# A change to a kernel

A Trainium2 kernel in raw Bass. Each change is traced through the code before it is run; then its result is given, and at the end why.

## The inputs

From the reference program:

~~~python
kernel_name = 'mk_seq_preln_d2_jaxref_r8_b5bab5'
~~~

The reference program's inputs, by name, type and shape:

~~~text
L0_attn_seq: float32 [2, 1024, 128]
L0_attn_ln_g: float32 [128]
L0_attn_ln_b: float32 [128]
L0_attn_in_proj_w: float32 [512, 128]
L0_attn_conv_w: float32 [256, 4]
L0_attn_conv_b: float32 [256]
L0_attn_x_proj_w: float32 [40, 256]
L0_attn_dt_proj_w: float32 [256, 8]
L0_attn_dt_proj_b: float32 [256]
L0_attn_A_log: float32 [256, 16]
L0_attn_D: float32 [256]
L0_attn_out_proj_w: float32 [128, 256]
L0_attn_res_scale: float32 []
L0_ffn_gate_W: float32 [128, 8]
L0_ffn_gate_b: float32 [8]
L0_ffn_W1: float32 [8, 128, 256]
L0_ffn_b1: float32 [8, 256]
L0_ffn_W2: float32 [8, 256, 128]
L0_ffn_b2: float32 [8, 128]
L0_ffn_ln_gamma: float32 [128]
L0_ffn_ln_beta: float32 [128]
L1_attn_Wq: float32 [6, 128, 128]
L1_attn_Wk: float32 [6, 128, 128]
L1_attn_bq: float32 [6, 128]
L1_attn_bk: float32 [6, 128]
L1_attn_ln1_w: float32 [6, 128]
L1_attn_ln1_b: float32 [6, 128]
L1_attn_ln2_w: float32 [6, 128]
L1_attn_ln2_b: float32 [6, 128]
L1_attn_ln3_w: float32 [6, 128]
L1_attn_ln3_b: float32 [6, 128]
L1_attn_W1: float32 [6, 512, 128]
L1_attn_b1: float32 [6, 512]
L1_attn_W2: float32 [6, 128, 512]
L1_attn_b2: float32 [6, 128]
L1_ffn_w_gate: float32 [352, 128]
L1_ffn_w_up: float32 [352, 128]
L1_ffn_w_down: float32 [128, 352]
~~~

## The kernel

This version passes the check below. Parts that the changes do not touch are left out, as marked.

~~~python
from contextlib import ExitStack
import concourse.bass as bass
from concourse import mybir
F32 = mybir.dt.float32
BF16 = mybir.dt.bfloat16
ALU = mybir.AluOpType
ACT = mybir.ActivationFunctionType
AX = mybir.AxisListType
T, D, NT = 2048, 128, 16
B, L, RT = 2, 1024, 8
NL, NHEAD, DH = 6, 16, 8
SPLIT = 9 * DH
EPS = 1e-5
ISD = float(1.0 / (8.0 ** 0.5))
WCOLS = 256 + 512 + 512 + 7 * 128 + 6
class Stream:
    def __init__(self, sems, name):
        self.sems, self.name, self.ops, self.seen = sems, name, [], {}
    def wait(self, *marks):
        for m in marks:
            if m is not None and self.seen.get(m[0], 0) < m[1]:
                self.seen[m[0]] = m[1]
                sem, v = self.sems.get(m[0]), m[1]
                self.ops.append([lambda e, sem=sem, v=v: e.wait_ge(sem, v), None, 0])
    def do(self, fn):
        self.ops.append([fn, None, 0])
    def sig(self, fn, name, by=1):
        sem = self.sems.get(name)
        mark = self.sems.bump(name, by)
        self.ops.append([lambda e: fn(e).then_inc(sem, by), name, 1])
        self.last = mark
        return mark
    def link(self, fn):
        m = self.sig(fn, self.name + "_chain")
        self.wait(m)
        return m
    def play(self, e):
        for op in self.ops:
            op[0](e)
class Sems:
    def __init__(self, nc, ctx):
        self.nc, self.ctx, self.made, self.count = nc, ctx, {}, {}
    def get(self, name):
        if name not in self.made:
            self.made[name] = self.ctx.enter_context(self.nc.semaphore("s_" + name))
            self.count[name] = 0
        return self.made[name]
    def bump(self, name, by):
        self.count[name] += by
        return (name, self.count[name])
POOLW = 320
LAG, LAGP = 2, 3
def build(nc, io):
    ctx = ExitStack()
    with ctx:
        sems = Sems(nc, ctx)
        PE, ACTE, DVE, POOL, SP = (Stream(sems, n) for n in ("pe", "act", "dve", "pool", "sp"))
        streams = (PE, ACTE, DVE, POOL, SP)
        def sbuf(c, name, shape, dt=F32):
            return c.enter_context(nc.sbuf_tensor(name, shape, dt))
        bank = [ctx.enter_context(nc.psum_tensor(f"bank{i}", [128, 1024], F32)) for i in range(4)]
        def pb(i):
            return bank[i // 2][:, (i % 2) * 512:(i % 2) * 512 + 512]
        def load(dst, src, name, *after):
            SP.wait(*after)
            return SP.sig(lambda e: e.dma_start(dst, src), name, 16)
        def fence(*dmas):
            marks = list(dmas)
            for s in (ACTE, DVE, POOL, PE):
                if s is PE:
                    PE.wait(*marks)
                marks.append(s.sig(FENCE[s.name], "fence_" + s.name))
            for s in streams:
                s.wait(*marks)
        X = sbuf(ctx, "X", [128, NT, D])
        ident = sbuf(ctx, "ident", [128, 128])
# ... lines 77 to 83 left out
        FENCE = {
# ... lines 85 to 95 left out
        CO = io["cols"]
        def c_(name, a=0, n=None):
            o, w = CO[name]
            n = w if n is None else n
            return cst[:, o + a:o + a + n]
        def layernorm(src, dst, n, c, tag, after):
            st = sbuf(c, tag + "_st", [128, n, 6])
            mv = sbuf(c, tag + "_mv", [128, n, 2])
            va = sbuf(c, tag + "_va", [128, n])
            rs = sbuf(c, tag + "_rs", [128, n])
            nb = sbuf(c, tag + "_nb", [128, n])
            out, rstd = [None] * n, {}
            def stats(q):
                w = slice(4 * q, 4 * q + 4)
                for i in range(4 * q, 4 * q + 4):
                    DVE.wait(*(after[i] if isinstance(after, dict) else after))
                    m = DVE.sig(lambda e, i=i: nc.vector.bn_stats(st[:, i, :], src[:, i, :]), "bn")
                DVE.wait(m)
                for i in range(4 * q, 4 * q + 4):
                    m = DVE.sig(lambda e, i=i: nc.vector.bn_aggr(mv[:, i, :], st[:, i, :]), "bn")
                DVE.wait(m)
                v = DVE.sig(lambda e: nc.vector.tensor_scalar(va[:, w], mv[:, w, 1], EPS, None, ALU.add), "ln_var")
                POOL.wait(v)
                rstd[q] = POOL.sig(lambda e: nc.gpsimd.tensor_tensor(rs[:, w], va[:, w], mhalf[:, 0:4], ALU.pow), "ln_rstd")
            def apply(q):
                w = slice(4 * q, 4 * q + 4)
                DVE.wait(rstd[q])
                m = DVE.sig(lambda e: nc.vector.scalar_tensor_tensor(nb[:, w], mv[:, w, 0], -1.0, rs[:, w], ALU.mult, ALU.mult), "ln_nb")
                ACTE.wait(m)
                for i in range(4 * q, 4 * q + 4):
                    if i % 2 == 0:
                        out[i] = DVE.sig(lambda e, i=i: nc.vector.tensor_scalar(
                            dst[:, i, :], src[:, i, :], mv[:, i, 0:1], rs[:, i:i + 1], ALU.subtract, ALU.mult), "ln_out")
                    else:
                        out[i] = ACTE.sig(lambda e, i=i: nc.scalar.activation(
                            dst[:, i, :], src[:, i, :], ACT.Identity, bias=nb[:, i:i + 1], scale=rs[:, i:i + 1]), "ln_out_act")
            for q in range(n // 4 + 1):
                if q < n // 4:
                    stats(q)
                if q:
                    apply(q - 1)
            DVE.wait(out[-1], out[-2])
            return out
        def transpose_all(src, done, banks, evac):
            outs = []
            for j in range(4):
                k = banks[j % len(banks)]
                if j >= len(banks):
                    PE.wait(outs[j - len(banks)])
                for t in range(4):
                    i = 4 * j + t
                    PE.wait(done[i])
                    f = lambda e, i=i, k=k, t=t: nc.tensor.transpose(pb(k)[:, t * 128:t * 128 + 128], src[:, i, :], ident[:, :])
                    m = PE.sig(f, "tr") if t == 3 else PE.do(f)
                outs.append(evac(j, pb(k), m))
            return outs
        pa = ExitStack()
        Z = sbuf(pa, "Z", [128, 2, T])
        XS = sbuf(pa, "XS", [128, 2, T])
        DT = sbuf(pa, "DT", [128, 2, T])
        U = sbuf(pa, "U", [128, 2, T])
# ... lines 157 to 161 left out
        SQ = sbuf(pa, "SQ", [128, RT, D])
        XI = sbuf(pa, "XI", [128, 2, 3 + L])
        T1 = sbuf(pa, "T1", [128, 2, L])
        T2 = sbuf(pa, "T2", [128, 2, L])
        MB = sbuf(pa, "MB", [96, 512], BF16)
        NB = 3
# ... lines 168 to 173 left out
        XNA = T1[:, 0, :].rearrange("p (n d) -> p n d", n=RT)
        XT = T2[:, 0, :]
        DR = XI[0:8, 0, 0:L]
        V, A_, G = nc.vector, nc.scalar, nc.gpsimd
        m_wa = load(wa[:, :], io["wa"], "ld_wa")
        m_ow = load(ow[:, :, :], io["ow"].rearrange("p (c d) -> p c d", c=2), "ld_ow")
        WAO = io["wa_cols"]
        def w_(name, a=0, n=None):
            o, w = WAO[name]
            n = w if n is None else n
            return wa[:, o + a:o + a + n]
# ... lines 185 to 189 left out
            def take():
                k = banks[turn[0] % len(banks)]
                turn[0] += 1
                PE.wait(m_bank.get(k))
                return k
# ... lines 195 to 335 left out
        def aside(n):
            for _ in range(n):
                for x in list(side):
                    try:
                        next(x)
                    except StopIteration:
                        side.remove(x)
        ACTE.wait(m_cst)
        m_A = ACTE.sig(lambda e: A_.activation(Aneg[:, :], c_("A_log"), ACT.Exp), "Aexp")
        DVE.wait(m_A, m_wa)
        m_A = DVE.sig(lambda e: V.tensor_scalar(Aneg[:, :], Aneg[:, :], -1.0, None, ALU.mult), "Aneg")
        m_sel = DVE.sig(lambda e: V.tensor_copy(sel[0:96, :, :], w_("e3")[0:96, :].unsqueeze(2).to_broadcast([96, 32, 128])), "sel")
        m_sel0 = DVE.sig(lambda e: V.memset(sel[96:128, :, :].bitcast(F32), 0.0), "sel")
        m_bc0 = DVE.sig(lambda e: V.memset(BC3[96:128, :].bitcast(F32), 0.0), "sel")
        for _ in prelude(0, [4, 5, 6, 7], [m_x], []):
            pass
        side.append(prelude(1, [6, 7], [m_x], m_ready[0]))
        PE.wait(m_sel, m_sel0, m_bc0)
        ACTE.wait(m_A)
        def ysum(g, c):
            PE.wait(m_mulC[g, c])
            k = (2 * g + c) % NB
            if g % 16 == 0:
                PE.wait(m_y2[g // 16 - 1, c] if g else None)
            for half in range(2):
                f = lambda e, half=half: nc.tensor.matmul(
                    bank[c][:, half * 512:half * 512 + 512], ident[:, :], hC[:, k, half * 512:half * 512 + 512],
                    start=(g % 16 == 0), stop=(g % 16 == 15))
                m = PE.sig(f, "ysum") if half else PE.do(f)
            m_y[g, c] = m
        def spread(g, row, dst, old, name):
            b = g // 16
            PE.wait(m_bcb[0])
            for half in range(2):
                sl = slice(b * L + half * 512, b * L + half * 512 + 512)
                f = lambda e, half=half, sl=sl: nc.tensor.matmul(
                    bank[2][:, half * 512:half * 512 + 512], sel[:, row, :], BC3[:, sl], start=True, stop=True)
                m = PE.sig(f, "bcast") if half else PE.do(f)
            ACTE.wait(m, *old)
            m_bcb[0] = ACTE.sig(lambda e: A_.activation(dst, bank[2][:, :], ACT.Copy), name)
            return m_bcb[0]
        def rows_b(g):
            m_bs[g] = spread(g, g % 16, Bs[:, g % 2, :], [m_db.get((g - 2, 0)), m_db.get((g - 2, 1))], "b_rows")
        def mul_c(g, c):
            k = (2 * g + c) % NB
            DVE.wait(m_scan[g, c], m_cs[g], m_y.get(divmod(2 * g + c - NB, 2)))
            m_mulC[g, c] = DVE.sig(lambda e: V.tensor_tensor(hC[:, k, :], Cs[:, g % 2, :], hs[:, c, :], ALU.mult), "mulC")
        for b in range(2):
            if b:
                side.append(finish(0))
            PE.wait(*m_ready[b])
            ACTE.wait(*m_ready[b])
            tok = slice(b * L, b * L + L)
            if b == 0:
                rows_b(0)
            for s in range(16):
# ... lines 392 to 398 left out
                if s < 15:
                    rows_b(g + 1)
                if (g - 2, 1) in m_mulC and (g - 2, 1) not in m_y:
                    ysum(g - 2, 1)
                m_cs[g] = spread(g, 16 + s, Cs[:, g % 2, :], [m_mulC.get((g - 2, 0)), m_mulC.get((g - 2, 1))], "c_rows")
                if g:
                    ysum(g - 1, 0)
                for c in range(2):
# ... lines 407 to 412 left out
                    m_scan[g, c] = DVE.sig(lambda e, k=k, c=c: V.tensor_tensor_scan(
                        hs[:, c, :], dA[:, k, :], dB[:, k, :], 0.0, ALU.mult, ALU.add), "scan")
                    if c == 0 and g:
                        mul_c(g - 1, 1)
                        if s == 0:
                            ysum(g - 1, 1)
                    if c:
                        mul_c(g, 0)
                if g == 31:
                    mul_c(g, 1)
                    ysum(g - 1, 1)
                aside(2 if b == 0 else 1)
            if b == 0:
                while side:
                    aside(1)
                PE.wait(*m_ready[1])
                rows_b(16)
        for c in range(2):
            ysum(31, c)
        while side:
            aside(1)
        for _ in finish(1):
            pass
        fence()
        pa.close()
        free = {}
        pm = ExitStack()
        W1 = sbuf(pm, "W1", [128, 8, 256])
        W2 = sbuf(pm, "W2", [128, 8, 2, 128])
        gw = sbuf(pm, "gw", [128, 8])
        mb = sbuf(pm, "mb", [128, 8 + 256])
        b2e = sbuf(pm, "b2e", [8, 128])
        m_w = load(W1[:, :, :], io["moe_w1"].rearrange("e d h -> d e h"), "ld_w1")
        m_w = load(W2[:, :, :, :], io["moe_w2"].rearrange("e (c p) d -> p (e c) d", p=128).rearrange("p (e c) d -> p e c d", c=2), "ld_w2")
        m_gw = load(gw[:, :], io["gate_w"], "ld_gw")
        m_b2e = load(b2e[:, :], io["moe_b2"], "ld_b2e")
        m_mb = load(mb[:, :], io["moe_bc"], "ld_mb")
        PE.wait(("ld_w1", 16), m_w, m_gw, m_b2e)
        DVE.wait(m_mb)
        POOL.wait(m_mb)
        R = sbuf(pm, "R", [128, NT, D])
        RTr = sbuf(pm, "RTr", [128, T])
        m_r = layernorm(X, R, NT, pm, "ln2", [])
        def evac_plain(dst, name):
            def evac(j, p, m):
                ACTE.wait(m)
                return ACTE.sig(lambda e: nc.scalar.activation(dst[:, j * 512:j * 512 + 512], p, ACT.Copy), name)
            return evac
        m_rt = transpose_all(R, m_r, [0, 1], evac_plain(RTr, "rt"))
        for i in range(NT):
            PE.wait(m_rt[i // 4])
            f = lambda e, i=i: nc.tensor.matmul(pb(2)[:, i * 8:i * 8 + 8], RTr[:, i * 128:i * 128 + 128], gw[:, :], start=True, stop=True)
            m = PE.sig(f, "gate") if i == NT - 1 else PE.do(f)
        GL, GM, G2 = (sbuf(pm, n, [128, NT, 8]) for n in ("GL", "GM", "G2"))
        OH = [sbuf(pm, "OH0", [128, NT, 8]), sbuf(pm, "OH1", [128, NT, 8])]
        VT = sbuf(pm, "VT", [128, 2, NT])
        kk = sbuf(pm, "kk", [128, NT])
        def bc8(a):
            return a.unsqueeze(2).to_broadcast([128, NT, 8])
        def rep(a):
            return a.unsqueeze(1).to_broadcast([128, NT, 8])
        gate_b, order8 = mb[:, 0:8], c_("order8")
        DVE.wait(m)
        DVE.link(lambda e: V.tensor_tensor(GL[:, :, :], pb(2)[:, 0:128].rearrange("p (n e) -> p n e", e=8), rep(gate_b), ALU.add))
        DVE.link(lambda e: V.tensor_reduce(kk[:, :], GL[:, :, :], AX.X, ALU.max))
        m = DVE.link(lambda e: V.tensor_tensor(GL[:, :, :], GL[:, :, :], bc8(kk[:, :]), ALU.subtract))
        ACTE.wait(m)
        m = ACTE.sig(lambda e: nc.scalar.activation(GL[:, :, :], GL[:, :, :], ACT.Exp), "gate_exp")
        DVE.wait(m)
        DVE.link(lambda e: V.tensor_reduce(kk[:, :], GL[:, :, :], AX.X, ALU.add))
        DVE.link(lambda e: V.reciprocal(kk[:, :], kk[:, :]))
        DVE.link(lambda e: V.tensor_tensor(GL[:, :, :], GL[:, :, :], bc8(kk[:, :]), ALU.mult))
        for i in range(2):
            v = VT[:, i, :]
            DVE.link(lambda e, v=v: V.tensor_reduce(v, GL[:, :, :], AX.X, ALU.max))
            DVE.link(lambda e, v=v: V.tensor_tensor(GM[:, :, :], GL[:, :, :], bc8(v), ALU.is_equal))
            DVE.link(lambda e: V.tensor_tensor(GM[:, :, :], GM[:, :, :], rep(order8), ALU.mult))
            DVE.link(lambda e: V.tensor_reduce(kk[:, :], GM[:, :, :], AX.X, ALU.max))
            m_oh = DVE.link(lambda e, i=i: V.tensor_tensor(OH[i][:, :, :], GM[:, :, :], bc8(kk[:, :]), ALU.is_equal))
            if i == 0:
                DVE.link(lambda e: V.scalar_tensor_tensor(GL[:, :, :], OH[0][:, :, :], -4.0, GL[:, :, :], ALU.mult, ALU.add))
        EO = [sbuf(pm, "EO0", [128, NT, D]), sbuf(pm, "EO1", [128, NT, D])]
        OT = sbuf(pm, "OT", [8, T])
        HS = sbuf(pm, "HS", [128, 3, 2, 512])
        BO = sbuf(pm, "BO", [128, NT, D])
        BT = sbuf(pm, "BT", [128, T])
        m_eo = {}
        for i in range(2):
            src = RTr if i == 0 else BT
            for j in range(4):
                for t in range(4):
                    PE.wait(m_oh, m_eo.get(("init", i - 1, 3)), m_rt[1], m_rt[3])
                    f = lambda e, i=i, j=j, t=t: nc.tensor.transpose(pb(j)[0:8, t * 128:t * 128 + 128], OH[i][:, 4 * j + t, :], ident[:, :])
                    m = PE.sig(f, "oht") if t == 3 else PE.do(f)
                ACTE.wait(m)
                m_ot = ACTE.sig(lambda e, j=j: nc.scalar.activation(OT[:, j * 512:j * 512 + 512], pb(j)[0:8, :], ACT.Copy), "oht_out")
            for j in range(4):
                PE.wait(m_ot)
                for t in range(4):
                    f = lambda e, j=j, t=t: nc.tensor.matmul(pb(j)[:, t * 128:t * 128 + 128],
                                                             OT[:, (4 * j + t) * 128:(4 * j + t) * 128 + 128], b2e[:, :], start=True, stop=True)
                    m = PE.sig(f, "b2init") if t == 3 else PE.do(f)
                ACTE.wait(m)
                m_eo["init", i, j] = ACTE.sig(lambda e, i=i, j=j: nc.scalar.activation(
                    EO[i][:, 4 * j:4 * j + 4, :], pb(j).rearrange("p (n d) -> p n d", n=4), ACT.Copy), "eo_init")
            PE.wait(m_eo["init", i, 3])
            DVE.wait(m_eo["init", i, 3])
            units = [(e_, j) for e_ in range(8) for j in range(4)]
            m_hs, m_o, m_acc = {}, {}, {}
            for n in range(len(units) + 1):
                if n < len(units):
                    ex, j = units[n]
                    for hc in range(2):
                        k = 2 * (n % 2) + hc
                        PE.wait(m_hs.get((n - 2, hc)))
                        if i == 1 and n < 4:
                            PE.wait(m_bt[j])
                        m = PE.sig(lambda e, k=k, ex=ex, hc=hc, j=j, src=src: nc.tensor.matmul(
                            pb(k), W1[:, ex, hc * 128:hc * 128 + 128], src[:, j * 512:j * 512 + 512], start=True, stop=True), "moe_up")
                        ACTE.wait(m, m_o.get(n - 3))
                        m_hs[n, hc] = ACTE.sig(lambda e, k=k, ex=ex, hc=hc, n=n: nc.scalar.activation(
                            HS[:, n % 3, hc, :], pb(k), ACT.Relu, bias=c_("moe_b1", ex * 2 + hc, 1)), "moe_relu")
                if n > 0:
                    q = n - 1
                    ex, j = units[q]
                    k = 4 + q % 2
                    PE.wait(m_hs[q, 0], m_hs[q, 1], m_acc.get(q - 2))
                    for t in range(4):
                        for hc in range(2):
                            f = lambda e, k=k, ex=ex, hc=hc, q=q, t=t: nc.tensor.matmul(
                                pb(k)[:, t * 128:t * 128 + 128], HS[:, q % 3, hc, t * 128:t * 128 + 128], W2[:, ex, hc, :],
                                start=(hc == 0), stop=(hc == 1))
                            m = PE.sig(f, "moe_down") if (t, hc) == (3, 1) else PE.do(f)
                    m_o[q] = m
                    DVE.wait(m, m_acc.get(q - 4))
                    for t in range(4):
                        f = lambda e, k=k, ex=ex, t=t, j=j, i=i: V.scalar_tensor_tensor(
                            EO[i][:, 4 * j + t, :], pb(k)[:, t * 128:t * 128 + 128], OH[i][:, 4 * j + t, ex:ex + 1],
                            EO[i][:, 4 * j + t, :], ALU.mult, ALU.add)
                        m = DVE.sig(f, "moe_acc") if t == 3 else DVE.do(f)
                    m_acc[q] = m
            DVE.wait(m_acc[31])
            if i == 0:
                m_bo = DVE.link(lambda e: V.scalar_tensor_tensor(BO[:, :, :], EO[0][:, :, :], 0.5, R[:, :, :], ALU.mult, ALU.add))
                PE.wait(m_hs[31, 1])
                m_bt = transpose_all(BO, [m_bo] * NT, [6, 7], evac_plain(BT, "bt"))
        for t in range(NT):
            DVE.link(lambda e, t=t: V.scalar_tensor_tensor(R[:, t, :], EO[0][:, t, :], VT[:, 0, t:t + 1], R[:, t, :], ALU.mult, ALU.add))
            DVE.link(lambda e, t=t: V.scalar_tensor_tensor(R[:, t, :], EO[1][:, t, :], VT[:, 1, t:t + 1], R[:, t, :], ALU.mult, ALU.add))
        m_ln = layernorm(R, BO, NT, pm, "ln3", [])
        gam = mb[:, 8:136].unsqueeze(1).to_broadcast([128, NT, 128])
        bet = mb[:, 136:264].unsqueeze(1).to_broadcast([128, NT, 128])
        DVE.link(lambda e: V.tensor_tensor(BO[:, :, :], BO[:, :, :], gam, ALU.mult))
        DVE.link(lambda e: V.tensor_tensor(BO[:, :, :], BO[:, :, :], bet, ALU.add))
        DVE.link(lambda e: V.tensor_tensor(X[:, :, :], X[:, :, :], BO[:, :, :], ALU.add))
        fence()
        pm.close()
        free = {}
        pt = ExitStack()
        CP, CG = 512, 1024 - POOLW
        rel = sbuf(pt, "rel", [128, 1920])
        WL = sbuf(pt, "WL", [128, 2, WCOLS])
        H = sbuf(pt, "H", [128, 2, 2, RT, 129])
        QS = sbuf(pt, "QS", [128, 3, NHEAD, 512], BF16)
        KS = sbuf(pt, "KS", [128, 2, NHEAD, L], BF16)
        NE = 4
        E = sbuf(pt, "E", [128, NE, L])
        acc = sbuf(pt, "acc", [128, 2, L])
        ET = sbuf(pt, "ET", [128, L])
        PQ = sbuf(pt, "PQ", [128, 6, 512], BF16)
        QF = sbuf(pt, "QF", [128, 2, 2, 128])
        hT = sbuf(pt, "hT", [128, 2, 128])
        fT = sbuf(pt, "fT", [128, 4, 128])
        za = sbuf(pt, "za", [128, 2, 128])
        h1 = sbuf(pt, "h1", [128, 2, 128])
        h2 = za
        dg = sbuf(pt, "dg", [128, 2, 128])
        tp = sbuf(pt, "tp", [128, POOLW])
        sm = sbuf(pt, "sm", [128, 64])
        NM, ZS, RZ = sm[:, 0:4], sm[:, 4:12], sm[:, 12:20]
        st = sbuf(pt, "st", [128, 2, 10])
        smp = sbuf(pt, "smp", [128, 2])
        bqs = sbuf(pt, "bqs", [128, 2])
        m_rel = load(rel[:, :], io["rel"], "ld_rel")
        scr = io["scratch"]
        m_wl = {}
        m_wl[0] = load(WL[:, 0, :], io["wl"][0, :, :], "ld_wl0")
        m_wl[1] = load(WL[:, 1, :], io["wl"][1, :, :], "ld_wl1")
        m_z = POOL.sig(lambda e: G.memset(QS[64:128, :, :, :].bitcast(F32), 0.0), "zrows")
        m_z = POOL.sig(lambda e: G.memset(KS[64:128, :, :, :].bitcast(F32), 0.0), "zrows")
        POOL.wait(m_z)
        m_one = POOL.sig(lambda e: G.memset(H[:, :, :, :, 128:129], 1.0), "ones")
        POOL.wait(m_one, m_rel)
        DVE.wait(m_rel)
        PE.wait(m_rel)
        wo = {"wqk": 0, "w1": 256, "w2": 768, "ln": 1280, "bqk": 1280 + 896, "b1": 1280 + 898}
        def wl(l, name, a, n):
            return WL[:, l % 2, wo[name] + a:wo[name] + a + n]
        m_unit = {}
        m_half = {}
        m_sc, m_mx, m_ex = {}, {}, {}
        m_wp, m_wd, m_wg, m_dg, m_rz, m_tp = {}, {}, {}, {}, {}, {}
        m_misc = [None]
        taken = [False]
        m_stored = [None]
        m_split = [None, None]
        m_h, m_ln = {}, {}
        pend = []
        m_attend = [None]
        m_turned = {}
        halves = [(l, b, hf) for l in range(NL) for b in range(B) for hf in range(2)]
        m_qfree = {}
        def bank7():
            while taken[0]:
                yield 1
            taken[0] = True
            PE.wait(m_misc[0])
        def project(l, b, r, a):
            src = H[:, l % 2, b, r, 0:128]
            p = pb(7)
            yield from bank7()
            PE.wait(m_h[l, b, r])
            m = PE.sig(lambda e: nc.tensor.transpose(p[:, 0:128], src, ident[:, :]), "pj_t")
            yield 2
            ACTE.wait(m)
            m = ACTE.sig(lambda e: nc.scalar.activation(hT[:, a, :], p[:, 0:128], ACT.Copy), "pj_tc")
            yield 2
            PE.wait(m, m_wl[l])
            for i in range(2):
                f = lambda e, i=i: nc.tensor.matmul(p[:, i * 128:i * 128 + 128], wl(l, "wqk", i * 128, 128), hT[:, a, :], start=True, stop=True)
                m = PE.sig(f, "pj_qk") if i else PE.do(f)
            yield
            if (l, "bq") not in m_wl:
                ACTE.wait(m_wl[l])
                m_wl[l, "bq"] = ACTE.sig(lambda e: nc.scalar.activation(bqs[:, l % 2:l % 2 + 1], wl(l, "bqk", 0, 1), ACT.Copy, scale=ISD), "bq_scaled")
            ACTE.wait(m, m_split[a], m_wl[l, "bq"])
            ACTE.do(lambda e: nc.scalar.activation(QF[:, a, 0, :], p[:, 0:128], ACT.Identity, bias=bqs[:, l % 2:l % 2 + 1], scale=ISD))
            m = m_misc[0] = ACTE.sig(lambda e: nc.scalar.activation(QF[:, a, 1, :], p[:, 128:256], ACT.Identity, bias=wl(l, "bqk", 1, 1)), "pj_out")
            taken[0] = False
            c0 = (r % 4) * 128
            cs = slice(c0, c0 + 128)
            yield
            POOL.wait(m, m_stored[0] if r % 4 == 0 else None)
            POOL.link(lambda e: G.tensor_scalar(PQ[:, 0:2, cs], QF[:, a, :, :], 1.0, 0.0, ALU.mult, ALU.add))
            POOL.link(lambda e: G.tensor_tensor(QF[:, a, :, :], QF[:, a, :, :], PQ[:, 0:2, cs], ALU.subtract))
# ... lines 658 to 660 left out
            if r % 4 == 3:
# ... lines 662 to 664 left out
                m_stored[0] = SP.sig(lambda e: e.dma_start(dst, PQ[:, :, :]), "pq_store", 16)
                pend.append(((l, b, hf), m_stored[0]))
            yield
        def stack(key, stored):
            l, b, hf = key
            n = halves.index(key)
            SP.wait(stored, m_z, m_unit.get((l - 1, b)), m_qfree.get(n - 3))
            s = n % 3
            for i in range(3):
                for j in range(3):
                    r0 = i * 24 + j * 8
                    qsrc = scr[b, hf, 2 * i, :, :].rearrange("(h d) t -> d h t", d=8)
                    ksrc = scr[b, hf, 2 * j + 1, :, :].rearrange("(h d) t -> d h t", d=8)
                    SP.sig(lambda e, r0=r0, qsrc=qsrc: e.dma_start(QS[r0:r0 + 8, s, :, :], qsrc), f"stack{b}{hf}", 16)
                    m = SP.sig(lambda e, r0=r0, ksrc=ksrc: e.dma_start(KS[r0:r0 + 8, b, :, hf * 512:hf * 512 + 512], ksrc), f"stack{b}{hf}", 16)
            m_half[key] = m
        def stack_ready():
            while pend:
                (l, b, hf), stored = pend[0]
                n = halves.index((l, b, hf))
                if (n >= 3 and n - 3 not in m_qfree) or (l and (l - 1, b) not in m_unit):
                    break
                stack(*pend.pop(0))
        def tile_ln(src, dst, w, bb, a, key):
            s = st[:, a, :]
            m = DVE.sig(lambda e: V.bn_stats(s[:, 0:6], src), "tile_bn")
            yield 1
            DVE.wait(m)
            m = DVE.sig(lambda e: V.bn_aggr(s[:, 6:8], s[:, 0:6]), "tile_bn")
            yield 1
            DVE.wait(m)
            m = DVE.sig(lambda e: V.tensor_scalar(s[:, 8:9], s[:, 7:8], EPS, None, ALU.add), "tile_var")
            POOL.wait(m)
            m_p = POOL.sig(lambda e: G.tensor_tensor(smp[:, a:a + 1], s[:, 8:9], mhalf[:, 0:1], ALU.pow), "tile_rstd")
            m_c = DVE.sig(lambda e: V.scalar_tensor_tensor(dst, src, s[:, 6:7], w, ALU.subtract, ALU.mult), "tile_cent")
            yield
            DVE.wait(m_p, m_c)
# ... lines 702 to 797 left out
        def advance():
            for x in list(bg):
                if left.get(x, 0) > 1:
                    left[x] -= 1
                    continue
                try:
                    left[x] = next(x) or 3
                except StopIteration:
                    bg.remove(x)
        left = {}
        for b in range(B):
            for r in range(0, RT, 2):
# ... lines 810 to 812 left out
                stack_ready()
        heads = [(l, b, r, h) for l in range(NL) for b in range(B) for r in range(RT) for h in range(NHEAD)]
        N = len(heads)
        def scores(g):
            l, b, r, h = heads[g]
            if h == 0 and r == 0:
                PE.wait(m_half[l, b, 0], m_half[l, b, 1])
            PE.wait(m_ex.get(g - 3))
            q = QS[:, halves.index((l, b, r // 4)) % 3, h, (r % 4) * 128:(r % 4) * 128 + 128]
            for half in range(2):
                f = lambda e, half=half: nc.tensor.matmul(
                    bank[g % 3][:, half * 512:half * 512 + 512], q, KS[:, b, h, half * 512:half * 512 + 512], start=True, stop=True)
                m = PE.sig(f, "scores") if half else PE.do(f)
            m_sc[g] = m
            if h == 15 and r == 7:
                m_unit[l, b] = m
            if h == 15 and r % 4 == 3:
                m_qfree[halves.index((l, b, r // 4))] = m
        def soft(g):
            DVE.wait(m_sc[g], m_ex.get(g - 4))
            m_mx[g] = DVE.sig(lambda e: V.tensor_reduce(NM[:, g % 4:g % 4 + 1], bank[g % 3][:, :], AX.X, ALU.max, negate=True), "rowmax")
            ACTE.wait(m_mx[g], m_wp.get(g - NE), m_wd.get(g - NE), m_tp.get(g - NE), m_rz.get(g - 8))
            m_ex[g] = ACTE.sig(lambda e: nc.scalar.activation(
                E[:, g % NE, :], bank[g % 3][:, :], ACT.Exp, bias=NM[:, g % 4:g % 4 + 1],
                accum_out=ZS[:, g % 8:g % 8 + 1]), "exp")
        def recip(g):
            DVE.wait(m_ex[g], m_dg.get(g - 8), m_tp.get(g - 8))
            m_rz[g] = DVE.sig(lambda e: V.reciprocal(RZ[:, g % 8:g % 8 + 1], ZS[:, g % 8:g % 8 + 1]), "rz")
        def weigh(g):
            l, b, r, h = heads[g]
            tile = g // NHEAD
            a = tile % 2
            m = m_rz[g]
# ... lines 846 to 853 left out
        def diag(g):
            rz = RZ[:, g % 8:g % 8 + 1]
            ACTE.wait(m_rz[g], m_wp.get(g - 2))
            m_dg[g] = ACTE.sig(lambda e: nc.scalar.activation(dg[:, g % 2, :], ident[:, :], ACT.Copy, scale=rz), "diag")
        def add_pool(g):
            l, b, r, h = heads[g]
            tile = g // NHEAD
            a = tile % 2
            o = 896 - r * 128
            g0 = rel[:, o + CG:o + L] if h == 0 else acc[:, a, CG:L]
            POOL.wait(m_tp[g], m_wg.get(g - 1), m_turned.get(tile - 2))
            m_wg[g] = POOL.sig(lambda e: G.tensor_tensor(acc[:, a, CG:L], tp[:, :], g0, ALU.add), "weigh_pool")
        def weigh_pe(g):
            l, b, r, h = heads[g]
            a = g // NHEAD % 2
            if h == 0:
                PE.wait(m_avg[0])
                o = 896 - r * 128
                PE.do(lambda e: nc.tensor.matmul(pb(6), ident[:, :], rel[:, o:o + CP], start=True, stop=False))
            PE.wait(m_dg[g])
            m_wp[g] = PE.sig(lambda e: nc.tensor.matmul(pb(6), dg[:, g % 2, :], E[:, g % NE, 0:CP], start=False, stop=(h == 15)), "weigh_pe")
        scores(0)
        scores(1)
        for g in range(N + 4):
            if g + 2 < N:
                scores(g + 2)
            advance()
            if g < N:
                soft(g)
            if 0 <= g - LAG - 1 < N:
                weigh(g - LAG - 1)
                add_pool(g - LAG - 1)
            advance()
            if 0 <= g - LAG < N:
                recip(g - LAG)
                diag(g - LAG)
            if 0 <= g - LAGP < N:
                weigh_pe(g - LAGP)
                if heads[g - LAGP][3] == 15:
                    assert len(bg) < 3
                    bg.append(post(*heads[g - LAGP][:3], (g - LAGP) // NHEAD))
            stack_ready()
            advance()
        while bg:
            advance()
        fence()
        pt.close()
        pf = ExitStack()
        I_, NBL = 352, 22
        XN = sbuf(pf, "XF", [128, NT, D])
        XQ = sbuf(pf, "XQ", [128, NT, D])
        XQT = sbuf(pf, "XQT", [128, T])
        wg = sbuf(pf, "wg", [128, 6, 128])
        wd = sbuf(pf, "wd", [128, I_])
        wq = sbuf(pf, "wq", [128, 6, 128])
        wdq = sbuf(pf, "wdq", [128, I_])
        wT = sbuf(pf, "wT", [128, 2, 384])
        wdT = sbuf(pf, "wdT", [128, 3, 128])
        m_fw = load(wg[:, :, :], io["f_gu"].rearrange("(n p) d -> p n d", p=128), "ld_fgu")
        m_fd = load(wd[:, :], io["f_down"], "ld_fd")
        QA = sbuf(pf, "QA", [128, 2, T])
        QP = sbuf(pf, "QP", [128, 2, T])
        QC = sbuf(pf, "QC", [128, 2, 2, 128])
        uses = [0]
        m_qz = [None, None]
        def quant(src, dst, n, after):
            k = uses[0] % 2
            uses[0] += 1
            nb = n // 16
            a, c = QA[:, k, 0:n], QP[:, k, 0:n]
            s, rs = QC[:, k, 0, 0:nb], QC[:, k, 1, 0:nb]
            v3 = lambda x: x.rearrange("p (n k) -> p n k", k=16)
            up = lambda x: x.unsqueeze(2).to_broadcast([128, nb, 16])
            DVE.wait(*after, m_qz[k])
            DVE.link(lambda e: V.tensor_reduce(s, v3(src), AX.X, ALU.max, apply_absolute_value=True))
            DVE.link(lambda e: V.tensor_scalar(s, s, 1.0 / 6.0, 1e-12, ALU.mult, ALU.max))
            DVE.link(lambda e: V.reciprocal(rs, s))
            DVE.link(lambda e: V.tensor_scalar(rs, rs, 1.0 - 2.0 ** -22, None, ALU.mult))
            DVE.link(lambda e: V.tensor_tensor(v3(a), v3(src), up(rs), ALU.mult))
            DVE.link(lambda e: V.tensor_scalar(c.bitcast(mybir.dt.uint32), a.bitcast(mybir.dt.uint32), 0x7F800000, None, ALU.bitwise_and))
            DVE.link(lambda e: V.tensor_scalar(c, c, 1.0, 1.5 * 2.0 ** 22, ALU.max, ALU.mult))
            DVE.link(lambda e: V.tensor_tensor(a, a, c, ALU.add))
# ... lines 936 to 941 left out
        for i in range(6):
            PE.wait(m1)
            f = lambda e, i=i: nc.tensor.transpose(pb(i // 3)[:, (i % 3) * 128:(i % 3) * 128 + 128], wq[:, i, :], ident[:, :])
            m = PE.sig(f, "wt") if i == 5 else PE.do(f)
        for i in range(3):
            PE.wait(m2)
            w = min(128, I_ - i * 128)
            f = lambda e, i=i, w=w: nc.tensor.transpose(pb(2)[0:w, i * 128:i * 128 + 128], wdq[:, i * 128:i * 128 + w], ident[:, :])
            m = PE.sig(f, "wt") if i == 2 else PE.do(f)
        ACTE.wait(m)
        ACTE.do(lambda e: nc.scalar.activation(wT[:, 0, :], pb(0)[:, 0:384], ACT.Copy))
        ACTE.do(lambda e: nc.scalar.activation(wT[:, 1, :], pb(1)[:, 0:384], ACT.Copy))
        ACTE.do(lambda e: nc.scalar.activation(wdT[:, 0:2, :], pb(2)[:, 0:256].rearrange("p (n d) -> p n d", n=2), ACT.Copy))
        m_wt = ACTE.sig(lambda e: nc.scalar.activation(wdT[0:96, 2, :], pb(2)[0:96, 256:384], ACT.Copy), "wt_out")
        ms = layernorm(X, XN, NT, pf, "ln5", [])
        flat = lambda x: x[:, :, :].rearrange("p n d -> p (n d)")
        mx = []
# ... lines 959 to 961 left out
        PE.wait(m_wt)
        m_q = transpose_all(XQ, mx, [6, 7], evac_plain(XQT, "xqt"))
        GT = 2
        HH = sbuf(pf, "HH", [128, 2, GT, I_])
        HQ = sbuf(pf, "HQ", [128, 2, GT, I_])
        ee = sbuf(pf, "ee", [128, 2, I_])
        HT = sbuf(pf, "HT", [128, 2, 3, 128])
# ... lines 969 to 972 left out
        def gate_up(grp):
            for t in range(GT):
                i = GT * grp + t
                k = i % 2
                PE.wait(m_q[i // 4], m_hh.get(i - 2))
                for a in range(2):
                    f = lambda e, i=i, a=a, k=k: nc.tensor.matmul(pb(2 * k + a)[:, 0:I_], XQT[:, i * 128:i * 128 + 128], wT[:, a, 0:I_], start=True, stop=True)
                    m = PE.sig(f, "gateup") if a else PE.do(f)
                ACTE.wait(m, m_hh.get(i - 2))
                m = ACTE.sig(lambda e, k=k: nc.scalar.activation(ee[:, k, :], pb(2 * k)[:, 0:I_], ACT.Silu), "fsilu")
                DVE.wait(m)
                m_hh[i] = DVE.sig(lambda e, k=k, t=t: V.tensor_tensor(HH[:, grp % 2, t, :], pb(2 * k + 1)[:, 0:I_], ee[:, k, :], ALU.mult), "swiglu")
        def down(grp):
            for t in range(GT):
# ... lines 987 to 989 left out
                for c in range(3):
                    w = min(128, I_ - c * 128)
                    f = lambda e, c=c, w=w, t=t, k=k: nc.tensor.transpose(
                        pb(4 + k)[0:w, c * 128:c * 128 + 128], HQ[:, grp % 2, t, c * 128:c * 128 + w], ident[:, :])
                    m = PE.sig(f, "ht") if c == 2 else PE.do(f)
                m_turn[grp] = m
# ... lines 996 to 1006 left out
        NG = NT // GT
# ... lines 1008 to 1029 left out
def kernel(**inputs):
# ... lines 1031 to 1035 left out
    def cols(parts):
        at, where, arrs = 0, {}, []
        for name, a in parts:
            full = np.zeros((128, a.shape[1]), f32)
            full[0:a.shape[0], :] = a
            where[name] = (at, a.shape[1])
            at += a.shape[1]
            arrs.append(full)
        return np.ascontiguousarray(np.concatenate(arrs, axis=1)), where
    def per_chan(a):
        return a.reshape(-1, 128).T
    def rows(a):
        return np.broadcast_to(a.reshape(1, -1), (128, a.size))
# ... lines 1049 to 1089 left out
    io = {k: nc.dram_tensor("in_" + k, v.shape, F32, kind="ExternalInput").ap() for k, v in arrays.items()}
    io["cols"], io["wa_cols"] = cst_cols, wa_cols
    io["scratch"] = nc.dram_tensor("scratch", (2, 2, 6, 128, 512), BF16, kind="Internal").ap()
    io["out"] = nc.dram_tensor("out_0", (2048, 128), F32, kind="ExternalOutput").ap()
# ... lines 1094 to 1097 left out
~~~

## The check

Each version is built for the chip and then run in the instruction-level simulator with its race detector on. The run must end, and the outputs must be finite and agree with the reference within bounds. A version can fail by a data race, a semaphore race, a deadlock, NaN or inf, wrong values, a read of memory that it has not written, or a refusal by the build. The simulator fills memory that was never written with NaN and refuses most reads of bytes that still belong to an earlier tile.

## Change 1, to the kernel above

~~~diff
--- before.py
+++ after.py
@@ -437,6 +437,9 @@
         pa.close()
         free = {}
         pm = ExitStack()
+        pk = ExitStack()
+        QS = sbuf(pk, "QS", [128, 3, NHEAD, 512], BF16)
+        KS = sbuf(pk, "KS", [128, 2, NHEAD, L], BF16)
         W1 = sbuf(pm, "W1", [128, 8, 256])
         W2 = sbuf(pm, "W2", [128, 8, 2, 128])
         gw = sbuf(pm, "gw", [128, 8])
@@ -453,6 +456,11 @@
         R = sbuf(pm, "R", [128, NT, D])
         RTr = sbuf(pm, "RTr", [128, T])
         m_r = layernorm(X, R, NT, pm, "ln2", [])
+        m_z = POOL.sig(lambda e: G.memset(QS[64:128, :, :, :].bitcast(F32), 0.0), "zrows")
+        m_z = POOL.sig(lambda e: G.memset(KS[64:128, :, :, :].bitcast(F32), 0.0), "zrows")
+        bet = mb[:, 136:264].unsqueeze(1).to_broadcast([128, NT, 128])
+        POOL.wait(*m_r)
+        m_bet = POOL.sig(lambda e: G.tensor_tensor(X[:, :, :], X[:, :, :], bet, ALU.add), "beta_in")
         def evac_plain(dst, name):
             def evac(j, p, m):
                 ACTE.wait(m)
@@ -473,7 +481,7 @@
             return a.unsqueeze(1).to_broadcast([128, NT, 8])
         gate_b, order8 = mb[:, 0:8], c_("order8")
         DVE.wait(m)
-        DVE.link(lambda e: V.tensor_tensor(GL[:, :, :], pb(2)[:, 0:128].rearrange("p (n e) -> p n e", e=8), rep(gate_b), ALU.add))
+        m_gl = DVE.link(lambda e: V.tensor_tensor(GL[:, :, :], pb(2)[:, 0:128].rearrange("p (n e) -> p n e", e=8), rep(gate_b), ALU.add))
         DVE.link(lambda e: V.tensor_reduce(kk[:, :], GL[:, :, :], AX.X, ALU.max))
         m = DVE.link(lambda e: V.tensor_tensor(GL[:, :, :], GL[:, :, :], bc8(kk[:, :]), ALU.subtract))
         ACTE.wait(m)
@@ -482,88 +490,104 @@
         DVE.link(lambda e: V.tensor_reduce(kk[:, :], GL[:, :, :], AX.X, ALU.add))
         DVE.link(lambda e: V.reciprocal(kk[:, :], kk[:, :]))
         DVE.link(lambda e: V.tensor_tensor(GL[:, :, :], GL[:, :, :], bc8(kk[:, :]), ALU.mult))
+        m_oh = []
         for i in range(2):
             v = VT[:, i, :]
             DVE.link(lambda e, v=v: V.tensor_reduce(v, GL[:, :, :], AX.X, ALU.max))
             DVE.link(lambda e, v=v: V.tensor_tensor(GM[:, :, :], GL[:, :, :], bc8(v), ALU.is_equal))
             DVE.link(lambda e: V.tensor_tensor(GM[:, :, :], GM[:, :, :], rep(order8), ALU.mult))
             DVE.link(lambda e: V.tensor_reduce(kk[:, :], GM[:, :, :], AX.X, ALU.max))
-            m_oh = DVE.link(lambda e, i=i: V.tensor_tensor(OH[i][:, :, :], GM[:, :, :], bc8(kk[:, :]), ALU.is_equal))
+            m_oh.append(DVE.link(lambda e, i=i: V.tensor_tensor(OH[i][:, :, :], GM[:, :, :], bc8(kk[:, :]), ALU.is_equal)))
             if i == 0:
                 DVE.link(lambda e: V.scalar_tensor_tensor(GL[:, :, :], OH[0][:, :, :], -4.0, GL[:, :, :], ALU.mult, ALU.add))
         EO = [sbuf(pm, "EO0", [128, NT, D]), sbuf(pm, "EO1", [128, NT, D])]
         OT = sbuf(pm, "OT", [8, T])
         HS = sbuf(pm, "HS", [128, 3, 2, 512])
         BO = sbuf(pm, "BO", [128, NT, D])
-        BT = sbuf(pm, "BT", [128, T])
-        m_eo = {}
-        for i in range(2):
-            src = RTr if i == 0 else BT
+        m_bank7 = {6: None, 7: None}
+        m_eo, m_hs, m_o, m_acc, m_bo, m_bt = {}, {}, {}, {}, {}, {}
+        def init(i):
+            PE.wait(m_oh[i])
+            m_ot = {}
             for j in range(4):
+                k = 6 + j % 2
+                PE.wait(m_bank7[k])
                 for t in range(4):
-                    PE.wait(m_oh, m_eo.get(("init", i - 1, 3)), m_rt[1], m_rt[3])
-                    f = lambda e, i=i, j=j, t=t: nc.tensor.transpose(pb(j)[0:8, t * 128:t * 128 + 128], OH[i][:, 4 * j + t, :], ident[:, :])
+                    f = lambda e, k=k, j=j, t=t: nc.tensor.transpose(pb(k)[0:8, t * 128:t * 128 + 128], OH[i][:, 4 * j + t, :], ident[:, :])
                     m = PE.sig(f, "oht") if t == 3 else PE.do(f)
                 ACTE.wait(m)
-                m_ot = ACTE.sig(lambda e, j=j: nc.scalar.activation(OT[:, j * 512:j * 512 + 512], pb(j)[0:8, :], ACT.Copy), "oht_out")
+                m_bank7[k] = m_ot[j] = ACTE.sig(lambda e, j=j, k=k: nc.scalar.activation(OT[:, j * 512:j * 512 + 512], pb(k)[0:8, :], ACT.Copy), "oht_out")
             for j in range(4):
-                PE.wait(m_ot)
+                k = 6 + j % 2
+                PE.wait(m_ot[j], m_bank7[k])
                 for t in range(4):
-                    f = lambda e, j=j, t=t: nc.tensor.matmul(pb(j)[:, t * 128:t * 128 + 128],
-                                                             OT[:, (4 * j + t) * 128:(4 * j + t) * 128 + 128], b2e[:, :], start=True, stop=True)
+                    f = lambda e, k=k, j=j, t=t: nc.tensor.matmul(pb(k)[:, t * 128:t * 128 + 128],
+                                                                  OT[:, (4 * j + t) * 128:(4 * j + t) * 128 + 128], b2e[:, :], start=True, stop=True)
                     m = PE.sig(f, "b2init") if t == 3 else PE.do(f)
                 ACTE.wait(m)
-                m_eo["init", i, j] = ACTE.sig(lambda e, i=i, j=j: nc.scalar.activation(
-                    EO[i][:, 4 * j:4 * j + 4, :], pb(j).rearrange("p (n d) -> p n d", n=4), ACT.Copy), "eo_init")
-            PE.wait(m_eo["init", i, 3])
-            DVE.wait(m_eo["init", i, 3])
-            units = [(e_, j) for e_ in range(8) for j in range(4)]
-            m_hs, m_o, m_acc = {}, {}, {}
-            for n in range(len(units) + 1):
-                if n < len(units):
-                    ex, j = units[n]
+                m_bank7[k] = m_eo[i, j] = ACTE.sig(lambda e, j=j, k=k: nc.scalar.activation(
+                    EO[i][:, 4 * j:4 * j + 4, :], pb(k).rearrange("p (n d) -> p n d", n=4), ACT.Copy), "eo_init")
+        def second(j):
+            k = 6 + j % 2
+            PE.wait(m_bo[j], m_bank7[k])
+            for t in range(4):
+                f = lambda e, k=k, j=j, t=t: nc.tensor.transpose(pb(k)[:, t * 128:t * 128 + 128], BO[:, 4 * j + t, :], ident[:, :])
+                m = PE.sig(f, "tr") if t == 3 else PE.do(f)
+            ACTE.wait(m)
+            m_bank7[k] = m_bt[j] = ACTE.sig(lambda e, j=j, k=k: nc.scalar.activation(RTr[:, j * 512:j * 512 + 512], pb(k), ACT.Copy), "bt")
+        units = [(i, e_, j) for i in range(2) for e_ in range(8) for j in range(4)]
+        PE.wait(m_gl)
+        for n in range(len(units) + 1):
+            if n < len(units):
+                i, ex, j = units[n]
+                for hc in range(2):
+                    k = 2 * (n % 2) + hc
+                    PE.wait(m_hs.get((n - 2, hc)))
+                    if i == 1 and ex == 0:
+                        PE.wait(m_bt[j])
+                    m = PE.sig(lambda e, k=k, ex=ex, hc=hc, j=j: nc.tensor.matmul(
+                        pb(k), W1[:, ex, hc * 128:hc * 128 + 128], RTr[:, j * 512:j * 512 + 512], start=True, stop=True), "moe_up")
+                    ACTE.wait(m, m_o.get(n - 3))
+                    m_hs[n, hc] = ACTE.sig(lambda e, k=k, ex=ex, hc=hc, n=n: nc.scalar.activation(
+                        HS[:, n % 3, hc, :], pb(k), ACT.Relu, bias=c_("moe_b1", ex * 2 + hc, 1)), "moe_relu")
+            if n > 0:
+                q = n - 1
+                i, ex, j = units[q]
+                k = 4 + q % 2
+                PE.wait(m_hs[q, 0], m_hs[q, 1], m_acc.get(q - 2))
+                for t in range(4):
                     for hc in range(2):
-                        k = 2 * (n % 2) + hc
-                        PE.wait(m_hs.get((n - 2, hc)))
-                        if i == 1 and n < 4:
-                            PE.wait(m_bt[j])
-                        m = PE.sig(lambda e, k=k, ex=ex, hc=hc, j=j, src=src: nc.tensor.matmul(
-                            pb(k), W1[:, ex, hc * 128:hc * 128 + 128], src[:, j * 512:j * 512 + 512], start=True, stop=True), "moe_up")
-                        ACTE.wait(m, m_o.get(n - 3))
-                        m_hs[n, hc] = ACTE.sig(lambda e, k=k, ex=ex, hc=hc, n=n: nc.scalar.activation(
-                            HS[:, n % 3, hc, :], pb(k), ACT.Relu, bias=c_("moe_b1", ex * 2 + hc, 1)), "moe_relu")
-                if n > 0:
-                    q = n - 1
-                    ex, j = units[q]
-                    k = 4 + q % 2
-                    PE.wait(m_hs[q, 0], m_hs[q, 1], m_acc.get(q - 2))
-                    for t in range(4):
-                        for hc in range(2):
-                            f = lambda e, k=k, ex=ex, hc=hc, q=q, t=t: nc.tensor.matmul(
-                                pb(k)[:, t * 128:t * 128 + 128], HS[:, q % 3, hc, t * 128:t * 128 + 128], W2[:, ex, hc, :],
-                                start=(hc == 0), stop=(hc == 1))
-                            m = PE.sig(f, "moe_down") if (t, hc) == (3, 1) else PE.do(f)
-                    m_o[q] = m
-                    DVE.wait(m, m_acc.get(q - 4))
-                    for t in range(4):
-                        f = lambda e, k=k, ex=ex, t=t, j=j, i=i: V.scalar_tensor_tensor(
-                            EO[i][:, 4 * j + t, :], pb(k)[:, t * 128:t * 128 + 128], OH[i][:, 4 * j + t, ex:ex + 1],
-                            EO[i][:, 4 * j + t, :], ALU.mult, ALU.add)
-                        m = DVE.sig(f, "moe_acc") if t == 3 else DVE.do(f)
-                    m_acc[q] = m
-            DVE.wait(m_acc[31])
-            if i == 0:
-                m_bo = DVE.link(lambda e: V.scalar_tensor_tensor(BO[:, :, :], EO[0][:, :, :], 0.5, R[:, :, :], ALU.mult, ALU.add))
-                PE.wait(m_hs[31, 1])
-                m_bt = transpose_all(BO, [m_bo] * NT, [6, 7], evac_plain(BT, "bt"))
-        for t in range(NT):
-            DVE.link(lambda e, t=t: V.scalar_tensor_tensor(R[:, t, :], EO[0][:, t, :], VT[:, 0, t:t + 1], R[:, t, :], ALU.mult, ALU.add))
-            DVE.link(lambda e, t=t: V.scalar_tensor_tensor(R[:, t, :], EO[1][:, t, :], VT[:, 1, t:t + 1], R[:, t, :], ALU.mult, ALU.add))
+                        f = lambda e, k=k, ex=ex, hc=hc, q=q, t=t: nc.tensor.matmul(
+                            pb(k)[:, t * 128:t * 128 + 128], HS[:, q % 3, hc, t * 128:t * 128 + 128], W2[:, ex, hc, :],
+                            start=(hc == 0), stop=(hc == 1))
+                        m = PE.sig(f, "moe_down") if (t, hc) == (3, 1) else PE.do(f)
+                m_o[q] = m
+                if q in (0, 8):
+                    init(q // 8)
+                if q - 1 in m_o and units[q - 1][:2] == (0, 7):
+                    second(units[q - 1][2])
+                DVE.wait(m, m_acc.get(q - 4), m_eo[i, j])
+                for t in range(4):
+                    f = lambda e, k=k, ex=ex, t=t, j=j, i=i: V.scalar_tensor_tensor(
+                        EO[i][:, 4 * j + t, :], pb(k)[:, t * 128:t * 128 + 128], OH[i][:, 4 * j + t, ex:ex + 1],
+                        EO[i][:, 4 * j + t, :], ALU.mult, ALU.add)
+                    m = DVE.sig(f, "moe_acc") if t == 3 else DVE.do(f)
+                m_acc[q] = m
+                w = slice(4 * j, 4 * j + 4)
+                if (i, ex) == (0, 7):
+                    DVE.wait(m)
+                    m_bo[j] = DVE.link(lambda e, w=w: V.scalar_tensor_tensor(BO[:, w, :], EO[0][:, w, :], 0.5, R[:, w, :], ALU.mult, ALU.add))
+                if i == 1 and 8 <= q - 32 < 24:
+                    t = q - 40
+                    DVE.link(lambda e, t=t: V.scalar_tensor_tensor(R[:, t, :], EO[0][:, t, :], VT[:, 0, t:t + 1], R[:, t, :], ALU.mult, ALU.add))
+                if (i, ex) == (1, 7):
+                    DVE.wait(m)
+                    for t in range(4 * j, 4 * j + 4):
+                        DVE.link(lambda e, t=t: V.scalar_tensor_tensor(R[:, t, :], EO[1][:, t, :], VT[:, 1, t:t + 1], R[:, t, :], ALU.mult, ALU.add))
         m_ln = layernorm(R, BO, NT, pm, "ln3", [])
         gam = mb[:, 8:136].unsqueeze(1).to_broadcast([128, NT, 128])
-        bet = mb[:, 136:264].unsqueeze(1).to_broadcast([128, NT, 128])
+        DVE.wait(m_bet)
         DVE.link(lambda e: V.tensor_tensor(BO[:, :, :], BO[:, :, :], gam, ALU.mult))
-        DVE.link(lambda e: V.tensor_tensor(BO[:, :, :], BO[:, :, :], bet, ALU.add))
         DVE.link(lambda e: V.tensor_tensor(X[:, :, :], X[:, :, :], BO[:, :, :], ALU.add))
         fence()
         pm.close()
@@ -573,8 +597,6 @@
         rel = sbuf(pt, "rel", [128, 1920])
         WL = sbuf(pt, "WL", [128, 2, WCOLS])
         H = sbuf(pt, "H", [128, 2, 2, RT, 129])
-        QS = sbuf(pt, "QS", [128, 3, NHEAD, 512], BF16)
-        KS = sbuf(pt, "KS", [128, 2, NHEAD, L], BF16)
         NE = 4
         E = sbuf(pt, "E", [128, NE, L])
         acc = sbuf(pt, "acc", [128, 2, L])
@@ -598,9 +620,6 @@
         m_wl = {}
         m_wl[0] = load(WL[:, 0, :], io["wl"][0, :, :], "ld_wl0")
         m_wl[1] = load(WL[:, 1, :], io["wl"][1, :, :], "ld_wl1")
-        m_z = POOL.sig(lambda e: G.memset(QS[64:128, :, :, :].bitcast(F32), 0.0), "zrows")
-        m_z = POOL.sig(lambda e: G.memset(KS[64:128, :, :, :].bitcast(F32), 0.0), "zrows")
-        POOL.wait(m_z)
         m_one = POOL.sig(lambda e: G.memset(H[:, :, :, :, 128:129], 1.0), "ones")
         POOL.wait(m_one, m_rel)
         DVE.wait(m_rel)
@@ -898,6 +917,7 @@
             advance()
         fence()
         pt.close()
+        pk.close()
         pf = ExitStack()
         I_, NBL = 352, 22
         XN = sbuf(pf, "XF", [128, NT, D])
~~~

### Trace

1. Hunks in order.
- H1: QS, KS allocated in a new stack `pk`, opened after `pm = ExitStack()` and before W1; they now live through the MoE phase.
- H2: QS/KS memsets of partitions 64:128 move here; new POOL op `X += bet` after `POOL.wait(*m_r)`, mark m_bet.
- H3: m_gl names the DVE read of pb(2).
- H4: m_oh becomes a list; BT removed; `init(i)` and `second(j)` use banks 6/7 with m_bank7; `second` writes RTr; one 64-unit loop; R updates spread into it; DVE waits m_bet; beta add on BO removed.
- H5, H6: the old QS/KS allocation, memsets and `POOL.wait(m_z)` removed.
- H7: `pk.close()` after `pt.close()`.

2. Does the MoE phase still fit in SBUF? Bytes per partition:
- QS 3*16*512*2 = 49152; KS 2*16*1024*2 = 65536; sum 114688.
- W1 8192, W2 8192, gw 32, mb 1056, b2e 512: 17984.
- R 8192, RTr 8192: 16384.
- ln2 stats: 384+128+64+64+64 = 704; ln3 the same: 1408.
- GL, GM, G2, OH0, OH1: 5*512 = 2560; VT 128; kk 64: 2752.
- EO 16384, OT 8192, HS 3*2*512*4 = 12288, BO 8192: 45056.
- Sum 198272. With X 8192 and ident 512: 206976, plus the tensors of lines 77 to 83, which are left out (cst and mhalf among them).
The Trainium skill, SBUF — State Buffer, gives 224 KiB active and about 208 KiB = 212992 after the descriptor scratch, leaving about 6000 bytes. A cross-check from the passing attention phase, without its layernorm tensors: rel 7680, WL 2*2182*4 = 17456, H 16512, QS+KS 114688, E 16384, acc 8192, ET 4096, PQ 6144, QF 2048, hT 1024, fT 2048, za 1024, h1 1024, dg 1024, tp 1280, sm 256, st 80, smp 8, bqs 8 = 200976. That exceeds 198272 by 2704 over the same outer tensors, so the new peak is below a peak known to build.

3. Allocation order: QS, KS, then pm tensors; `pm.close()` frees those above; pt on top; `pt.close()`, then `pk.close()`. Strictly last in, first out. The names QS and KS are each allocated once. The memsets follow the `fence()` before `pa.close()`, so the reused pa bytes have no pending readers.

4. QS/KS zero rows against the stack DMAs (rows 0..71, overlapping 64..71). `SP.wait(stored, m_z, ...)` remains; m_z is ("zrows", 2), which covers both increments. The dropped `POOL.wait(m_z)` only separated the memsets from the H memset, different bytes; the MoE `fence()` now stands between as well.

5. POOL write of X. Readers: bn_stats and tensor_scalar on DVE, activation on ACT. `POOL.wait(*m_r)` waits all 16 outputs on ln_out and ln_out_act. The bn_stats ops finished earlier through `DVE.wait(m)` before bn_aggr, and those precede the outputs. mb: `POOL.wait(m_mb)`. All operands SBUF, fp32, legal for GpSimd. The next X access is the DVE add after `DVE.wait(m_bet)`. Arithmetic: X + bet + BO*gam equals the old sum up to rounding. No other read of X in the phase is printed.

6. Banks 0 to 3, first up-matmuls. The old PE waits on m_rt[1], m_rt[3] are gone from init, but the gate loop has `PE.wait(m_rt[i // 4])` up to i=15, so m_rt[3] is met and banks 0, 1 are evacuated. n=1 writes banks 2, 3; the DVE read of pb(2) is closed by `PE.wait(m_gl)`. Later reuse: `m_hs[n-2, hc]`, now continuous across n=32 (waits m_hs[30]). HS slot n%3: ACT waits m_o[n-3].

7. init(0) at q=0 (n=1). PE waits m_oh[0]. j=0 bank 6, j=1 bank 7, first use in this phase after the fence; j=2 waits m_bank7[6] = m_ot[0]; j=3 m_ot[1]. Second loop j=0: m_ot[0], m_bank7[6] = m_ot[2]; j=1: m_ot[3]; j=2: m_eo[0,0]; j=3: m_eo[0,1]. Every overwrite follows the ACT read. DVE accumulation waits m_eo[i, j], present from q=0. `EO[i]` in the lambda binds init's own parameter i, so late binding is harmless. Banks 6 and 7 are two halves of bank[3], each 512 fp32, a whole bank.

8. init(1) at q=8. Does ACT overwrite OT while init(0)'s b2init matmuls still read it? j=0: transposes wait m_bank7[6] = m_eo[0,2]; ACT writes OT[0:512], read by b2init j=0. ACT earlier waited b2init marks up to j=3 before m_eo[0,3], and the Trainium skill, TensorE: Matmul & The Clock Gate, states matmuls end in program order. Ordered. m_oh[1] is a DVE link mark emitted before the loop, so no cycle.

9. second(j). units 28..31 are (0,7,j). Called at q=29,30,31,32 for j=0..3; m_bo[j] was set at q=28+j, one trip earlier. RTr block j is overwritten by ACT: last reader is moe_up of unit 28+j. ACT waits on "tr", issued on PE after that matmul, and earlier waited on that moe_up mark for the Relu. Up for n=32+j needs m_bt[j], set at iteration n=30+j; the key exists. Readers n=32+j wait m_bt[j]; later units 36+ follow on PE after waits already met. Bank: j=0 waits m_bank7[6] = m_eo[1,2]; j=2 waits m_bt[0].

10. Deadlock? At n=30 PE: up(30), down(29) waits acc[27], then waits m_bo[0], which needs acc[28], needing down(28), issued earlier. ACT: relu(30), then bt(0) waits tr, available. DVE waits only on down marks already issued ahead, on m_eo and on its own earlier marks. All waits point backwards in emission order.

11. Same-engine DVE hazards.
- BO block j: `DVE.wait(m)` on acc[28+j] (last of four ops; the DVE queue is strict FIFO per the Trainium skill, PSUM — Partial Sum Buffer), the same form as the old m_acc[31] wait.
- EO chain: m_acc[q-4]; at q=32..35 it refers to EO[0], harmless; EO[1] init covered by m_eo[1,j].
- R += VT0*EO0 for q=40..55, t=0..15: R was read by m_bo links (waited at q≤31); EO[0] finished by waits at 28..31. Each link waits itself.
- R += VT1*EO1 at q=60..63, tiles 4j..4j+3: all first updates done by q=55; `DVE.wait(m)` covers EO[1]. The order of additions matches the old one.
- R is read by PE in the first transpose_all; DVE has m_gl behind it through gate, m_rt.

12. ln3 writes BO, which PE read in second(j). DVE waited down(63), which follows the transposes on PE and m_bt[j] waits. ACT waited "tr" itself. The Silu, stack and post parts are untouched or left out.

13. Semaphores: "tr" and "bt" are incremented by one engine each; "beta_in" is new, one more semaphore. Down banks 4, 5 keep `m_acc[q-2]` continuous across i.

14. Weighing: no fault certain. Residual risks are the allocator with padding (peak below the known one) and the two-stack lifetime. The riskiest new access is ACT overwriting RTr in `second`, closed by `ACTE.wait(m)` on "tr" and by `PE.wait(m_bt[j])` for readers. The version should pass.

Verdict before the run: it passes the check (chance of passing: 85 in 100).

### Result

The version failed with a data race.

~~~text
RaceCondition: Serialization hazard (Pool instruction with Q7 core 4 writing SBUF partitions 64-79 then Pool instruction with Q7 core 0 writing SBUF partitions 64-79): the earlier instruction is Pool instruction #89 and engine Pool is only synchronized with Pool instructions through #87 when the current instruction issues; two Q7 cores both reading, or both writing, the same 16 SBUF partitions at the same time can corrupt data and hang the Pool engine (seen on trn2 hardware). Make the Pool engine wait for the earlier instruction's completion before it issues the current one.
Earlier instruction:
I-46835 :  PL TensorTensor wait:S[s_ln_var]>=12 out=[dt.float32@ln2_rs_set+12:[[16, 128], [1, 4]]] in=[dt.float32@ln2_va_set+12:[[16, 128], [1, 4]], dt.float32@mhalf_set:[[16, 128], [1, 4]]] op=AluOpType.pow  update:S[s_ln_rstd]++1
Current instruction:
I-46836 :  PL Memset out=[dt.float32@QS_set+786432:[[12288, 64], [1, 12288]]] mode=Const constant=0  update:S[s_zrows]++1
~~~

## Trying a fix

The earlier instruction is Pool #89, the fourth ln2 `ln_rstd` pow, and the current one is the QS memset. Q7 cores are counted from the operand's start partition. The pow starts at 0, so core 4 writes partitions 64-79; `QS[64:128, ...]` starts at 64, so core 0 writes them. Pool knows its work only through #87, the second pow, by way of DVE's `ln_var` increment. The moved memset set this off: `fence()` formerly preceded it. A wait for `POOL.last`, here the fourth pow, is needed before it. The same slip follows: the `beta_in` add starts at 0 after the KS memset started at 64, and `m_r` does not cover `zrows`. Adding `m_z` to that wait mends it. The two memsets share start partition 64.

~~~diff
--- before.py
+++ after.py
@@ -457,8 +457,9 @@
         RTr = sbuf(pm, "RTr", [128, T])
         m_r = layernorm(X, R, NT, pm, "ln2", [])
+        POOL.wait(POOL.last)
         m_z = POOL.sig(lambda e: G.memset(QS[64:128, :, :, :].bitcast(F32), 0.0), "zrows")
         m_z = POOL.sig(lambda e: G.memset(KS[64:128, :, :, :].bitcast(F32), 0.0), "zrows")
         bet = mb[:, 136:264].unsqueeze(1).to_broadcast([128, NT, 128])
-        POOL.wait(*m_r)
+        POOL.wait(m_z, *m_r)
         m_bet = POOL.sig(lambda e: G.tensor_tensor(X[:, :, :], X[:, :, :], bet, ALU.add), "beta_in")
         def evac_plain(dst, name):
~~~

Both changes of start partition, from 0 to 64 and back to 0, now have a completion wait between them. The later Pool operations of this phase start at 0 like the add, and the fence precedes the H memset. Both waits name increments already emitted by Pool, so they add no cycle, tensor or semaphore. The remaining risk is a fault hidden in the reordered MoE loop, whose printed bank, RTr and OT waits hold on recount. Chance of passing: 88 in 100.

The patched version passed the check.

The run confirms that the patched version passes the check; it was not run on a chip. The patch cures the fault by ordering the Pool instructions at both changes of start partition. It gives up the overlap of Q7 cores between the last pow and the memsets, and between the memsets and the `beta_in` add. Every move of the change stays. No run tested the added `m_z` wait alone, so its need is not proven by one.

## Why change 1 failed

The rule comes from the message: two Q7 cores must not both write, or both read, the same 16 partitions at once, whatever the bytes. The Trainium skill, GPSIMD Engine Reference, says consecutive Pool instructions are no barrier between cores. Before the change, `fence()` and `POOL.wait(m_z)` stood around the memsets. The message reports the hazard as seen on trn2, but no chip run is shown here.

The trace in hindsight. No step listed the Pool neighbours of the moved memsets. Step 3 looked only for "pending readers" of the reused bytes.

Step 4 gave a wrong reason, although the MoE `fence()` that step 4 also names does order the memsets before the H memset: "The dropped `POOL.wait(m_z)` only separated the memsets from the H memset, different bytes". It assumed that Pool instructions on different bytes need no order. A wait that the passing kernel kept between ops on different bytes suggested another purpose: it stood between ops starting at partition 64 and one on all 128.

Step 5 checked `beta_in` against DVE and ACT but not against the memsets just before it. Step 14's "no fault certain" and its riskiest access were therefore wrong.

The space sums, 198272 and 200976, recount correctly for the tensors listed. The trace named no second fault, and the patched version's run showed none.

To carry over. When a Pool compute instruction is moved or added, check it against the Pool instructions before and after it. Where two of them both write, or both read, the same 16 partitions with different Q7 cores, because their operands start at different partitions, look for a completion wait or an explicit drain between them, even when the tensors differ.
